# A change to a kernel

A Trainium2 kernel in Tile for eight cores. Each change is traced through the code before it is run; then its result is given, and at the end why.

## The inputs

From the reference program:

~~~python
kernel_name = 'mk_adj_preln_d2_adj_128_77babb'
~~~

The reference program's inputs, by name, type and shape, before any split over the cores:

~~~text
x: bfloat16 [8, 2048, 128]
adj: bfloat16 [2048, 2048]
L0_gnn_Theta1: bfloat16 [640, 128]
L0_gnn_bias: bfloat16 [128]
L1_gnn_w: bfloat16 [128, 128]
L1_gnn_a_src: bfloat16 [128]
L1_gnn_a_dst: bfloat16 [128]
~~~

## The kernel

This version passes the check below.

~~~python
from concourse import mybir, bass, libnrt
A = mybir.AluOpType
AF = mybir.ActivationFunctionType
BF = mybir.dt.bfloat16
F32 = mybir.dt.float32
E = mybir.EngineType
NB = 16
EPS = 1e-5
SAFE = 13.0
def input_shard_spec():
    return {"x": (("core_a", "core_b", "hbm"), None, None)}
def route(arm, dst_rank):
    lg = arm.logical - arm.logical % 8 + dst_rank
    lg %= libnrt.TRN2_NUM_CORES_PER_NODE
    pd = libnrt.logical_to_physical_core_id(lg, arm.node_id_4, trn_type="TRN2")
    ps = arm.pa.phys
    pa = libnrt.PhysicalAddress.from_phys(pd)
    assert pd // 8 == ps // 8
    return pa, libnrt.get_dma_mask_from_physical(ps, pd)
def arrivals(arm, dst_rank):
    n = 0
    base = arm.logical - arm.logical % 8
    pd = libnrt.logical_to_physical_core_id((base + dst_rank) % 128, arm.node_id_4, trn_type="TRN2")
    for r in range(1, 8):
        ps = libnrt.logical_to_physical_core_id((base + r) % 128, arm.node_id_4, trn_type="TRN2")
        n += libnrt.get_dma_mask_from_physical(ps, pd).bit_count()
    return n
def kernel(tc, ins, outs):
    nc = tc.nc
    x, adj = ins["x"], ins["adj"]
    out = outs[0]
    pid = nc.partition_id()
    def rows(ap):
        return ap.rearrange("(c p t) f -> p c t f", c=4, t=4)
    groups = [list(range(8))]
    with tc.sbuf_pool(name="sb", bufs=1) as sb, tc.sbuf_pool(name="wk", bufs=3) as wk, \
            tc.psum_pool(name="pp", bufs=2) as pp:
        xs = sb.tile([128, NB, 128], BF, name="xs")
        adjs = sb.tile([128, NB, 2048], BF, name="adjs")
        a = [adjs[:, k, :] for k in range(NB)]
        a2 = [adjs[:, 2 * k:2 * k + 2, :].rearrange("p a b -> p (a b)") for k in range(NB // 2)]
        th = sb.tile([128, 5, 128], BF, name="th")
        wext = sb.tile([128, 129], BF, name="wext")
        bias = sb.tile([128, 128], BF, name="bias")
        nc.vector.memset(bias[:], 0.0)
        biasb = sb.tile([128, 128], BF, name="biasb")
        one0 = sb.tile([128, 128], BF, name="one0")
        nc.vector.memset(one0[:], 0.0)
        nc.vector.memset(one0[0:1, :], 1.0)
        zer = sb.tile([128, 512], BF, name="zer")
        nc.vector.memset(zer[:], 0.0)
        asd = sb.tile([128, 2, 128], BF, name="asd")
        for c in range(4):
            nc.sync.dma_start(out=xs[:, 4 * c:4 * c + 4, :], in_=rows(x[0])[:, c])
        av = rows(adj)
        for k in range(NB):
            if k < NB - 1:
                nc.sync.dma_start(out=a[k], in_=av[:, k // 4, k % 4])
            else:
                for q in range(4):
                    nc.sync.dma_start(out=a[k][:, 512 * q:512 * q + 512], in_=av[:, k // 4, k % 4, 512 * q:512 * q + 512])
            if k == 2:
                nc.sync.dma_start(out=bias[0:1, :], in_=ins["L0_gnn_bias"].rearrange("(a f) -> a f", a=1))
                nc.sync.dma_start(out=th[:], in_=ins["L0_gnn_Theta1"].rearrange("(m f) o -> f m o", m=5))
        nc.sync.dma_start(out=wext[:, 0:128], in_=ins["L1_gnn_w"][:, :])
        nc.sync.dma_start(out=asd[:, 0, :], in_=ins["L1_gnn_a_src"].rearrange("(a f) -> a f", a=1).to_broadcast([128, 128]))
        nc.sync.dma_start(out=asd[:, 1, :], in_=ins["L1_gnn_a_dst"].rearrange("(a f) -> a f", a=1).to_broadcast([128, 128]))
        evt = sb.tile([128, 8, 512], BF, name="evt")
        idn = sb.tile([128, 128], BF, name="idn")
        nc.gpsimd.memset(idn[:], 0.0)
        nc.gpsimd.affine_select(out=idn[:], in_=idn[:], pattern=[[-1, 128]], compare_op=A.not_equal,
                                fill=1.0, base=0, channel_multiplier=1)
        mone = sb.tile([128, 1], F32, name="mone")
        nc.gpsimd.memset(mone[:], -1.0)
        epst = sb.tile([128, 1], F32, name="epst")
        nc.gpsimd.memset(epst[:], EPS)
        def layernorm(src, dst, nd):
            n = src.shape[1]
            st = wk.tile([128, 4, 6], F32, name="st")
            mv = wk.tile([128, 4, 2], F32, name="mv")
            for t in range(n):
                nc.vector.bn_stats(st[:, t, :], src[:, t, :])
                nc.vector.bn_aggr(mv[:, t, :], st[:, t, :])
            rs = wk.tile([128, 4], F32, name="rs")
            nc.scalar.activation(rs[:, 0:n], mv[:, 0:n, 1], AF.Ln, bias=epst[:])
            nc.scalar.activation(rs[:, 0:n], rs[:, 0:n], AF.Exp, scale=-0.5)
            if nd < n:
                nm = wk.tile([128, 4], F32, name="nm")
                nc.vector.scalar_tensor_tensor(nm[:, nd:n], mv[:, nd:n, 0], -1.0, rs[:, nd:n], A.mult, A.mult)
            if nd:
                tmp = wk.tile([128, 4, 128], BF, name="lnt", bufs=1)
                for t in range(nd):
                    nc.vector.tensor_scalar(tmp[:, t, :], src[:, t, :], mv[:, t, 0:1], rs[:, t:t + 1], A.subtract, A.mult)
                nc.vector.tensor_scalar(dst[:, 0:nd, :], tmp[:, 0:nd, :], 0.0, None, A.max)
            for t in range(nd, n):
                nc.scalar.activation(dst[:, t, :], src[:, t, :], AF.Relu, bias=nm[:, t:t + 1], scale=rs[:, t:t + 1])
        nc.scalar.preload_act_table_set("natural_log_exp_and_others")
        h0 = [sb.tile([128, 4, 128], BF, name=f"h0_{c}") for c in range(4)]
        h0T = [sb.tile([128, 8, 128], BF, name=f"h0T_{c}") for c in range(2)]
        with tc.manual_schedule(engines={mybir.EngineType.Activation}):
            for c in range(4):
                layernorm(xs[:, 4 * c:4 * c + 4, :], h0[c][:], 4 if c == 0 else 2)
        t24 = wk.tile([128, 128], F32, name="t24", bufs=1)
        nc.vector.tensor_tensor(t24[:], th[:, 2, :], th[:, 4, :], A.add)
        thA = sb.tile([128, 128], BF, name="thA")
        nc.vector.tensor_tensor(thA[:], th[:, 0, :], t24[:], A.subtract)
        thB = sb.tile([128, 128], BF, name="thB")
        nc.vector.tensor_tensor(thB[:], th[:, 1, :], th[:, 3, :], A.add)
        thC = sb.tile([128, 128], BF, name="thC")
        nc.vector.tensor_scalar(thC[:], t24[:], 2.0, None, A.mult)
        mB = [sb.tile([128, 4, NB, 128], BF, name=f"mB{jc}") for jc in range(4)]
        wv = [a[k].rearrange("p (c q t) -> p c t q", c=4, t=4) for k in range(NB)]
        p1T = [sb.tile([128, 512], BF, name=f"p1T{c}") for c in range(4)]
        p1v = [p1T[c][:].rearrange("p (q t) -> p t q", t=4) for c in range(4)]
        xb = sb.tile([128, NB, 128], BF, name="xb")
        with tc.psum_pool(name="p1", bufs=1) as p1:
            acc = [p1.tile([128, 512], F32, name=f"acc{q}") for q in range(4)]
            for w in range(10):
                nc.tensor.matmul(acc[w % 4][:], lhsT=zer[:, 0:128], rhs=zer[:], start=True, stop=True)
            ms = tc.manual_schedule(engines={E.PE, E.DVE, E.Activation, E.Pool})
            Z = h0
            pz = [None] * 4
            def zB(c):
                pz[c] = pp.tile([128, 4, 128], F32, name=f"pz{c}", tag="pz" if c < 2 else "pt")
                for t in range(4):
                    nc.tensor.matmul(pz[c][:, t, :], lhsT=h0T[c // 2][:, 4 * (c % 2) + t, :], rhs=thB[:], start=(t == 0), stop=False,
                                     skip_group_check=True)
            mo = sb.tile([128, 4, 8, 128], BF, name="mo")
            par, sub = pid % 2, pid // 2
            def maskT(g):
                pt = pp.tile([128, 4, 2, 128], BF, name="pt")
                for m in range(2):
                    own = adjs[:, bass.ds(4 * g + 2 * m + par, 1), :].rearrange("p a (c q t) -> p c t (a q)", c=4, t=4)
                    for jc in range(4):
                        nc.tensor.transpose(pt[:, jc, m, :], own[:, jc, bass.ds(sub, 1), :].rearrange("p a q -> p (a q)"), idn[:])
                nc.vector.tensor_scalar(mo[:, :, 2 * g:2 * g + 2, :], pt[:], 0.0, None, A.is_gt)
            for k in range(NB):
                if k == NB - 1:
                    ms.__enter__()
                for q in range(4):
                    nc.tensor.matmul(acc[q][:], lhsT=h0[k // 4][:, k % 4, :], rhs=a[k][:, 512 * q:512 * q + 512],
                                     start=(k == 0), stop=(k == NB - 1))
                if k in (3, 7, 11):
                    maskT(k // 4)
                if k in (4, 5):
                    h = k - 4
                    pt = pp.tile([128, 8, 128], BF, name="pt")
                    for j in range(8):
                        nc.tensor.transpose(pt[:, j, :], h0[2 * h + j // 4][:, j % 4, :], idn[:])
                    nc.scalar.copy(h0T[h][:], pt[:])
                if k == 5:
                    px = pp.tile([128, 128], F32, name="pb", tag="pz")
                    nc.tensor.matmul(px[:], lhsT=one0[:], rhs=bias[:], start=True, stop=True)
                    nc.vector.tensor_copy(biasb[:], px[:])
                if k in (6, 7, 8, 9):
                    c = k - 6
                    px = pp.tile([128, 4, 128], F32, name="px", tag="pz")
                    for t in range(4):
                        nc.tensor.matmul(px[:, t, :], lhsT=h0T[c // 2][:, 4 * (c % 2) + t, :], rhs=thA[:], start=(t == 0), stop=True,
                                         skip_group_check=True)
                    for t in range(4):
                        nc.vector.tensor_tensor(xb[:, 4 * c + t, :], px[:, t, :], biasb[:], A.add)
                if k in (10, 11, 12, 13):
                    zB(k - 10)
            def zC(c, ev):
                for t in range(4):
                    nc.tensor.matmul(pz[c][:, t, :], lhsT=p1v[c][:, t, :], rhs=thC[:], start=False, stop=True,
                                     skip_group_check=True)
                if ev:
                    ev(Z[c][:], pz[c][:])
                else:
                    nc.vector.tensor_copy(Z[c][:, 0:2, :], pz[c][:, 0:2, :])
                    nc.scalar.copy(Z[c][:, 2:4, :], pz[c][:, 2:4, :])
            cc_cm = tc.collective(replica_groups=groups, shared_outs=[m[:] for m in mB], sems=4)
            cc = cc_cm.__enter__()
            def bcast(jc):
                cc.remote_dma_broadcast_einops(mB[jc][:].rearrange("p j (h m) f -> p (j h) (m f)", h=2),
                                               mo[:, jc].rearrange("p a b -> p (a b)"),
                                               remote_sem=cc.sems[jc], repeat="R p f -> S p R f")
            nc.vector.tensor_copy(p1T[0][:], acc[0][:])
            nc.scalar.copy(p1T[1][:], acc[1][:])
            nc.vector.tensor_copy(p1T[2][:], acc[2][:])
            nc.scalar.copy(p1T[3][:, 0:256], acc[3][:, 0:256])
            zC(0, nc.scalar.copy)
            nc.vector.tensor_copy(p1T[3][:, 256:512], acc[3][:, 256:512])
            zC(1, nc.vector.tensor_copy)
            zC(2, nc.scalar.copy)
            zC(3, None)
        wa = sb.tile([128, 2], F32, name="wa")
        wsb = sb.tile([128, 128], BF, name="wsb")
        wsq = sb.tile([128, 4], BF, name="wsq")
        safe = sb.tile([128, 1], F32, name="safe")
        unsafe = sb.tile([128, 1], mybir.dt.int32, name="unsafe")
        flag = []
        def avec():
            for q in range(2):
                tmp = wk.tile([128, 128], F32, name="wtmp", bufs=1)
                nc.vector.tensor_tensor(tmp[:], wext[:, 0:128], asd[:, q, :], A.mult)
                nc.vector.reduce_sum(wa[:, q:q + 1], tmp[:], axis=mybir.AxisListType.X)
            nc.vector.memset(wsb[:], 1.0)
            nc.vector.tensor_tensor(wsq[:, 0:2], wa[:], wa[:], A.mult)
        def guard():
            pf = pp.tile([128, 2], F32, name="pf", tag="pt")
            nc.tensor.matmul(pf[:], lhsT=wsb[:], rhs=wsq[:, 0:2], start=True, stop=True)
            nc.vector.reduce_sum(safe[:], pf[:], axis=mybir.AxisListType.X)
            nc.vector.tensor_scalar(safe[:], safe[:], SAFE, None, A.is_le)
            nc.vector.tensor_scalar(unsafe[:], safe[:], -1.0, 1.0, A.mult, A.add)
            nc.vector.tensor_scalar(wa[:], wa[:], safe[:], None, A.mult)
            nc.vector.tensor_scalar(wext[:, 0:128], wext[:, 0:128], safe[:], None, A.mult)
            nc.vector.tensor_copy(wext[:, 128:129], wa[:, 1:2])
            nc.vector.tensor_scalar(wsb[:], wsb[:], wa[:, 0:1], None, A.mult)
        x1all = sb.tile([128, NB, 128], F32, name="x1")
        x1 = [x1all[:, 4 * c:4 * c + 4, :] for c in range(4)]
        hh = [sb.tile([128, 4, 129], BF, name=f"hh{c}") for c in range(4)]
        dq = [sb.tile([128, 4], F32, name=f"dq{c}") for c in range(4)]
        dv = [sb.tile([128, 4], F32, name=f"dv{c}") for c in range(4)]
        r = sb.tile([128, 4, 512], BF, name="r")
        h2T = [p1T[c][:].rearrange("p (a b) -> p a b", a=4) for c in range(4)]
        pzs, lns, sd = {}, {}, {}
        order = [[(u, k) for u in range(2) for k in range(17)],
                 [(u, k) for ks in (range(12), range(12, 17)) for u in range(2) for k in ks]]
        def hop2(g, lo, hi):
            c, h = g // 2, g % 2
            if lo == 0:
                pzs[g] = pp.tile([128, 2, 128], F32, name="pz")
            for n, (u, k) in list(enumerate(order[g == 0]))[lo:hi]:
                t = 2 * h + u
                o = pzs[g][:, u, :]
                if k < NB:
                    nc.tensor.matmul(o, lhsT=wv[k][:, c, t, :], rhs=Z[k // 4][:, k % 4, :], start=(n == 0), stop=False, skip_group_check=True)
                else:
                    nc.tensor.matmul(o, lhsT=idn[:], rhs=xb[:, 4 * c + t, :], start=False, stop=True, skip_group_check=True)
        def xv(g):
            return x1[g // 2][:, 2 * (g % 2):2 * (g % 2) + 2, :]
        def post1(g):
            nc.vector.scalar_tensor_tensor(xv(g), pzs[g][:], 0.0, xs[:, 2 * g:2 * g + 2, :], A.max, A.add)
            st = wk.tile([128, 4, 6], F32, name="st")
            mv = wk.tile([128, 4, 2], F32, name="mv")
            for t in range(2):
                nc.vector.bn_stats(st[:, t, :], xv(g)[:, t, :])
            for t in range(2):
                nc.vector.bn_aggr(mv[:, t, :], st[:, t, :])
            rs = wk.tile([128, 4], F32, name="rs")
            lns[g] = mv, rs
        def post1b(g):
            mv, rs = lns[g]
            nc.scalar.activation(rs[:, 0:2], mv[:, 0:2, 1], AF.Ln, bias=epst[:])
            nc.scalar.activation(rs[:, 0:2], rs[:, 0:2], AF.Exp, scale=-0.5)
        def post2(g):
            mv, rs = lns[g]
            nm = wk.tile([128, 4], F32, name="nm")
            nc.vector.scalar_tensor_tensor(nm[:, 0:2], mv[:, 0:2, 0], -1.0, rs[:, 0:2], A.mult, A.mult)
            h2 = wk.tile([128, 2, 128], BF, name="h2", bufs=3)
            for t in range(2):
                nc.scalar.activation(h2[:, t, :], xv(g)[:, t, :], AF.Relu, bias=nm[:, t:t + 1], scale=rs[:, t:t + 1])
            lns[g] = h2
        def post3(g):
            c, h = g // 2, g % 2
            pt = pp.tile([128, 2, 128], BF, name="pt")
            for t in range(2):
                nc.tensor.transpose(pt[:, t, :], lns[g][:, t, :], idn[:])
            nc.scalar.copy(h2T[c][:, 2 * h:2 * h + 2, :], pt[:])
        def post4(g, between=None):
            c, h = g // 2, g % 2
            b = slice(2 * h, 2 * h + 2)
            ps = pp.tile([128, 258], F32, name="ps", tag="pt")
            for t in range(2):
                nc.tensor.matmul(ps[:, 256 + t:257 + t], lhsT=h2T[c][:, 2 * h + t, :], rhs=wext[:, 128:129], start=True, stop=True)
            nc.tensor.matmul(ps[:, 0:256], lhsT=wsb[:], rhs=h2T[c][:, b, :].rearrange("p a b -> p (a b)"), start=True, stop=True)
            if between:
                between()
            ph = pp.tile([128, 2, 128], F32, name="ph", tag="pt")
            for t in range(2):
                nc.tensor.matmul(ph[:, t, :], lhsT=h2T[c][:, 2 * h + t, :], rhs=wext[:, 0:128], start=True, stop=True)
            nc.scalar.activation(dq[c][:, b], ps[:, 256:258], AF.Exp, scale=0.8)
            nc.scalar.activation(r[:, c].rearrange("p (h m q) -> p m h q", h=2, m=2)[:, h], ps[:, 0:256].rearrange("p (h q) -> p h q", h=2),
                                 AF.Exp, scale=0.8)
            nc.scalar.activation(dv[c][:, b], ps[:, 256:258], AF.Exp, scale=0.2)
            sd[g] = ph
        def post5(g, act=False):
            c, h = g // 2, g % 2
            for t in range(2):
                o, v = hh[c][:, 2 * h + t, 0:128], dv[c][:, 2 * h + t:2 * h + t + 1]
                if act or t == 1:
                    nc.scalar.activation(o, sd[g][:, t, :], AF.Copy, scale=v)
                else:
                    nc.vector.tensor_scalar(o, sd[g][:, t, :], v, None, A.mult)
            nc.scalar.copy(hh[c][:, 2 * h:2 * h + 2, 128], dv[c][:, 2 * h:2 * h + 2])
        spare = [evt[:].rearrange("p a b -> p (a b)")]
        def ts(jc, ics, b0=0, b1=4, h=None):
            ni = len(ics)
            if h is None:
                if ni == 2:
                    tt = spare.pop()
                else:
                    tt = wk.tile([128, 2048], BF, name="tt", bufs=3)[:]
                tt = tt[:, 0:2048 * ni].rearrange("p (n j f) -> p n j f", n=ni, j=4)
                h = {"tt": tt}
                for n, ic in enumerate(ics):
                    h[ic] = (mB[jc][:].rearrange("p j (h c m) f -> p c j h (m f)", h=2, c=4)[:, ic],
                             tt[:, n].rearrange("p j (h f) -> p j h f", h=2))
            for t in range(b0, b1):
                nc.vector.tensor_scalar(h["tt"][:, :, t, :], r[:, ics[0]:ics[-1] + 1, :], dq[jc][:, t:t + 1], 1.0, A.mult, A.max)
            return h
        zed = {}
        def zs(jc, ics, b0=0, b1=4, h=None):
            h = ts(jc, ics, 0, 0) if h is None else h
            for t in range(b0, b1):
                nc.scalar.activation(h["tt"][:, :, t, :], r[:, ics[0]:ics[-1] + 1, :],
                                     AF.Relu, scale=dq[jc][:, t:t + 1], bias=mone[:])
            for ic in ics:
                zed[jc, ic] = h[ic][1]
            return h
        def tm(h, ic, eng=None, b=slice(0, 4), z=False, i=slice(0, 256)):
            m, w = h[ic][0][:, b, :, i], h[ic][1][:, b, :, i]
            (eng or nc.vector).tensor_tensor(w if z else m, m, w, A.mult)
        def P(jc, jb, ic, ib):
            return mB[jc][:, jb, 8 * (ib % 2) + 2 * ic + ib // 2, :]
        pg = {}
        done = {}
        def gat(ic, jcs, p2, half=(0, 1)):
            if ic not in pg:
                pool, tag = [(p2, "pg0"), (p2, "pg1"), (pp, "pz"), (pp, "pt")][ic]
                pg[ic] = [pool.tile([128, 2, 129], F32, name=f"pg{ic}_{h}", tag=tag) for h in range(2)]
                done[ic] = [0, 0]
            for jc in jcs:
                jc, z = jc if isinstance(jc, tuple) else (jc, False)
                for h in half:
                    done[ic][h] += 1
                for jb in range(4):
                    for t in range(4):
                        if t // 2 in half:
                            n = done[ic][t // 2]
                            nc.tensor.matmul(pg[ic][t // 2][:, t % 2, :], lhsT=zed[jc, ic][:, jb, t % 2, 128 * (t // 2):128 * (t // 2) + 128] if z else P(jc, jb, ic, t),
                                             rhs=hh[jc][:, jb, :], start=(n == 1 and jb == 0 and t % 2 == 0),
                                             stop=(n == (4, 4, 5, 6)[ic] and jb == 3), skip_group_check=True)
        res = {}
        tmps, rcs = {}, {}
        def fin1(ic, hs=None):
            if ic not in tmps:
                tmps[ic] = wk.tile([128, 4, 128], F32, name="fint", bufs=1)
                rcs[ic] = wk.tile([128, 4], F32, name="rc")
            rc = rcs[ic]
            for h in range(2) if hs is None else [hs]:
                nc.vector.reciprocal(rc[:, 2 * h:2 * h + 2], pg[ic][h][:, :, 128])
                for t in range(2):
                    b = 2 * h + t
                    nc.scalar.activation(tmps[ic][:, b, :], pg[ic][h][:, t, 0:128], AF.Copy, scale=rc[:, b:b + 1])
        def slow():
            wide = a2
            d, e = [wide[k].bitcast(F32) for k in range(2)]
            ng, ar = wide[2][:, 0:2048], wide[2][:, 2048:4096]
            hs = wide[3][:, 0:2048].rearrange("p (k f) -> p k f", f=128)
            pe = wide[3][:, 2048:4096]
            pT = wide[4][:, 0:2048].rearrange("p (k f) -> p k f", f=128)
            w0, wr, ones = [wide[4][:, 2048 + 128 * n:2176 + 128 * n] for n in range(3)]
            aa = wide[4][:, 2432:2688].rearrange("p (q f) -> p q f", q=2)
            ws = wide[4][:, 2688:2689]
            v2 = wide[4][:, 2816:4096].bitcast(F32)
            tmp, wv2, sc, mx = v2[:, 0:128], v2[:, 128:130], v2[:, 130:130 + NB], v2[:, 150:152]
            nc.sync.dma_start(out=w0, in_=ins["L1_gnn_w"][:, :])
            for q, n in enumerate(["L1_gnn_a_src", "L1_gnn_a_dst"]):
                nc.sync.dma_start(out=aa[:, q, :], in_=ins[n].rearrange("(a f) -> a f", a=1).to_broadcast([128, 128]))
                nc.vector.tensor_tensor(tmp, w0, aa[:, q, :], A.mult)
                nc.vector.reduce_sum(wv2[:, q:q + 1], tmp, axis=mybir.AxisListType.X)
            nc.vector.tensor_copy(ws, wv2[:, 0:1])
            nc.vector.memset(ones, 1.0)
            nc.vector.tensor_scalar(wr, ones, wv2[:, 1:2], None, A.mult)
            for c in range(4):
                p = pp.tile([128, 4, 128], F32, name="pd", tag="pt")
                nc.tensor.matmul(p[:].rearrange("p a b -> p (a b)"), lhsT=wr, rhs=h2T[c][:, :, :].rearrange("p a b -> p (a b)"), start=True, stop=True)
                nc.vector.tensor_copy(d.rearrange("p (c q t) -> p c t q", c=4, t=4)[:, c], p[:])
                p = pp.tile([128, 4, 128], F32, name="pd", tag="pt")
                for t in range(4):
                    nc.tensor.matmul(p[:, t, :], lhsT=h2T[c][:, t, :], rhs=w0, start=True, stop=True)
                nc.vector.tensor_copy(hs[:, 4 * c:4 * c + 4, :], p[:])
            pv = pe.rearrange("p (c q t) -> p c t q", c=4, t=4)
            p = pp.tile([128, NB], F32, name="pc", tag="pt")
            for k in range(NB):
                nc.tensor.matmul(p[:, k:k + 1], lhsT=h2T[k // 4][:, k % 4, :], rhs=ws, start=(k == 0), stop=True, skip_group_check=True)
            nc.vector.tensor_copy(sc[:, 0:NB], p[:])
            with tc.For_i(0, NB) as k:
                nc.sync.dma_start(out=ar, in_=adj.rearrange("(s t) w -> s t w", t=4)[bass.ds((k // 4) * 128, 128), bass.ds(k % 4, 1), :]
                                  .rearrange("s a w -> s (a w)"))
                nc.vector.tensor_scalar(e, d, sc[:, bass.ds(k, 1)], None, A.add)
                nc.vector.scalar_tensor_tensor(e, e, 0.2, e, A.mult, A.max)
                nc.vector.tensor_scalar(ng, ar, 0.0, -1e38, A.is_le, A.mult)
                nc.vector.tensor_tensor(e, e, ng, A.add)
                nc.vector.reduce_max(mx[:, 0:1], e, axis=mybir.AxisListType.X)
                nc.vector.tensor_scalar(mx[:, 0:1], mx[:, 0:1], -1.0, None, A.mult)
                nc.scalar.activation(pe, e, AF.Exp, bias=mx[:, 0:1])
                nc.vector.reduce_sum(mx[:, 1:2], pe, axis=mybir.AxisListType.X)
                nc.vector.reciprocal(mx[:, 1:2], mx[:, 1:2])
                for b in range(2):
                    p = pp.tile([128, 8, 128], BF, name="pq", tag="pt")
                    for j in range(8):
                        nc.tensor.transpose(p[:, j, :], pv[:, 2 * b + j // 4, j % 4, :], idn[:])
                    nc.vector.tensor_copy(pT[:, 8 * b:8 * b + 8, :], p[:])
                p = pp.tile([128, 128], F32, name="po", tag="pt")
                for j in range(NB):
                    nc.tensor.matmul(p[:], lhsT=pT[:, j, :], rhs=hs[:, j, :], start=(j == 0), stop=(j == NB - 1))
                xk = x1all[:, bass.ds(k, 1), :].rearrange("p a f -> p (a f)")
                nc.vector.scalar_tensor_tensor(xk, p[:], mx[:, 1:2], xk, A.mult, A.add)
        def fin2(ic, h=None):
            if ic not in res:
                res[ic] = wk.tile([128, 4, 128], BF, name="res", bufs=4)
            b = slice(0, 4) if h is None else slice(2 * h, 2 * h + 2)
            nc.vector.tensor_tensor(res[ic][:, b, :], tmps[ic][:, b, :], x1[ic][:, b, :], A.add)
        def fin(ic, h):
            if ic not in res:
                res[ic] = wk.tile([128, 4, 128], BF, name="res", bufs=4)
            rc = wk.tile([128, 4], F32, name="rc")
            nc.vector.reciprocal(rc[:, 0:2], pg[ic][h][:, :, 128])
            for t in range(2):
                b = 2 * h + t
                nc.vector.scalar_tensor_tensor(res[ic][:, b, :], pg[ic][h][:, t, 0:128], rc[:, t:t + 1],
                                               x1[ic][:, b, :], A.mult, A.add)
        ov = out[:, :, :].rearrange("r (c p t) f -> c r p (t f)", c=4, t=4)
        def send(ic, lo=0, hi=4, sem=None):
            sem = ex[0].sems[ic if sem is None else sem]
            lo, hi = 128 * lo, 128 * hi
            src = res[ic][:].rearrange("p a b -> p (a b)")[:, lo:hi]
            for arm in tc.SwitchCoreId([E.Pool], n=256):
                if arm.logical % 8:
                    pa, mask_ = route(arm, 0)
                    ex[0].remote_dma(ev[ic][:, arm.logical % 8, lo:hi], src, remote_sem=sem, pid=pa.pnc, routing_id=pa.rid,
                                     dma_engine_mask=mask_)
                else:
                    if ic == 0:
                        ex[0].wait_entry_barrier(synchronizes=ev)
                    ex[0].wait_inc(sem, arrivals(arm, 0), acquire=[ev[ic][:, 1:8, lo:hi]])
            nc.sync.dma_start(out=ov[ic][0][:, lo:hi], in_=src, cond=pid == 0)
            nc.sync.dma_start(out=ov[ic][1:8, :, lo:hi].rearrange("r p f -> p r f"), in_=ev[ic][:, 1:8, lo:hi], cond=pid == 0)
        ex = []
        ev = [v.rearrange("p (r f) -> p r f", r=8) for v in a2[0:3]] + [evt[:]]
        with tc.psum_pool(name="p2", bufs=2) as p2:
            PL = nc.gpsimd
            hop2(0, 0, 12)
            maskT(3)
            for jc in range(4):
                bcast(jc)
            avec()
            hop2(0, 12, 34)
            H = {}
            def tsq(key, jc, ics, j0, j1):
                for t in range(j0, j1):
                    def f(t=t):
                        H[key] = ts(jc, ics, t, t + 1, H.get(key))
                    yield f
            def arrive(jc):
                return 0, 0, lambda: cc.wait_inc(cc.sems[jc], 16, acquire=[mB[jc][:]])
            queue = [(.26, 1, f) for f in tsq("00", 0, [0], 0, 4)]
            queue += [arrive(0), (0, 1, lambda: tm(H["00"], 0, PL))]
            queue += [(.26, 2, f) for f in tsq("10", 1, [0], 0, 2)]
            queue += [arrive(1), (0, 2, lambda: tm(H["10"], 0, PL, slice(0, 2)))]
            queue += [(.26, 3, f) for f in tsq("10", 1, [0], 2, 4)]
            queue += [(0, 3, lambda: tm(H["10"], 0, PL, slice(2, 4)))]
            queue += [(.26, 3, f) for f in tsq("01", 0, [1], 0, 4)]
            queue += [(0, 3, lambda: tm(H["01"], 1, PL))]
            queue += [(.26, 3, f) for f in tsq("11", 1, [1], 0, 4)]
            queue += [(0, 3, lambda: tm(H["11"], 1, PL, slice(2, 4))), (.57, 3, lambda: tm(H["11"], 1, b=slice(0, 2)))]
            queue += [(.4, 4, f) for f in tsq("2", 2, [0, 1], 0, 2)]
            queue += [(.4, 5, f) for f in tsq("2", 2, [0, 1], 2, 4)]
            queue += [arrive(2), (0, 5, lambda: tm(H["2"], 1, PL))]
            queue += [(.57, 5, lambda b=b: tm(H["2"], 0, b=slice(b, b + 2))) for b in (0, 2)]
            def work(budget, half):
                while queue and queue[0][1] <= half and budget >= queue[0][0] - .05:
                    c, _, f = queue.pop(0)
                    f()
                    budget -= c
            for g in range(7):
                post1(g)
                if g > 0:
                    work(.9 if g < 6 else .6, g - 2)
                    hop2(g + 1, 0, 10)
                    if g == 2:
                        flag.append(nc.values_load(unsafe[0:1, 0:1], min_val=0, max_val=1))
                    post3(g - 1)
                    post1b(g)
                    hop2(g + 1, 10, 20)
                    post4(g - 1)
                    post2(g)
                    work(.35, g - 2)
                    post5(g - 1)
                    hop2(g + 1, 20, 34)
                    if g < 6:
                        work(.6, g - 1)
                else:
                    post1b(g)
                    post2(g)
                    hop2(g + 1, 0, 34)
                    guard()
            post1(7)
            work(.6, 5)
            spare[:0] = a2[3:]
            gat(0, [0], p2)
            post3(6)
            post1b(7)
            gat(0, [1], p2, (0,))
            post4(6)
            post2(7)
            gat(2, [0], p2)
            post3(7)
            gat(0, [1], p2, (1,))
            work(9, 5)
            post4(7, lambda: gat(1, [0], p2, (0,)))
            gat(1, [0], p2, (1,))
            cc.wait_inc(cc.sems[3], 16, acquire=[mB[3][:]])
            post5(6, True)
            post5(7, True)
            gat(0, [2], p2)
            gat(1, [1], p2)
            T3 = ts(3, [0, 1])
            T0 = zs(0, [2, 3])
            tm(T3, 0)
            gat(0, [3], p2)
            tm(T3, 1)
            T1 = ts(1, [2, 3])
            with tc.If(flag[0], preferred_fallthrough_block=True):
                slow()
            fin1(0)
            tm(T1, 2)
            fin2(0)
            tm(T0, 2, PL, slice(0, 2), z=True)
            cc_cm.__exit__(None, None, None)
            cc_cm = tc.collective(replica_groups=groups, shared_outs=ev, sems=6)
            ex.append(cc_cm.__enter__())
            tm(T0, 2, PL, slice(2, 4), z=True)
            gat(1, [2, 3], p2)
            send(0)
            T2 = zs(2, [3])
            T5 = ts(2, [2])
            tm(T0, 3, PL, slice(0, 2), z=True)
            fin1(1)
            gat(3, [0, 2], p2)
            tm(T0, 3, b=slice(2, 4), z=True)
            fin2(1)
            T4 = ts(3, [2, 3])
            tm(T4, 2)
            tm(T5, 2)
            send(1)
            tm(T1, 3, PL, slice(0, 2))
            tm(T1, 3, PL, slice(2, 4))
            gat(2, [1, (0, True)], p2)
            gat(3, [(0, True)], p2, (0,))
            gat(2, [3], p2)
            gat(3, [(0, True)], p2, (1,))
            gat(2, [2], p2, (0,))
            gat(2, [2], p2, (1,))
            tm(T4, 3)
            fin1(2, 0)
            tm(T2, 3, i=slice(0, 128), z=True)
            fin2(2, 0)
            send(2, 0, 2)
            gat(3, [3], p2)
            fin1(2, 1)
            tm(T2, 3, i=slice(128, 256), z=True)
            fin2(2, 1)
            send(2, 2, 4, 5)
            gat(3, [1, (2, True)], p2, (0,))
            gat(3, [1, (2, True)], p2, (1,))
            fin(3, 0)
            send(3, 0, 2)
            fin(3, 1)
            send(3, 2, 4, 4)
        ms.__exit__(None, None, None)
        cc_cm.__exit__(None, None, None)
~~~

## The check

Each version is built for the chip and then run in the instruction-level simulator with its race detector on. The run must end, and the outputs must be finite and agree with the reference within bounds. A version can fail by a data race, a semaphore race, a deadlock, NaN or inf, wrong values, a read of memory that it has not written, or a refusal by the build. The simulator fills memory that was never written with NaN and refuses most reads of bytes that still belong to an earlier tile. Tile gives a tile its slot at its first write; tiles of one tag take their slots in the order in which the code first writes them, while other ready work may be reordered; a deadlock over slots is found when the kernel is built.

## Change 1, to the kernel above

~~~diff
--- before.py
+++ after.py
@@ -287,7 +287,7 @@
                     nc.vector.tensor_scalar(o, sd[g][:, t, :], v, None, A.mult)
             nc.scalar.copy(hh[c][:, 2 * h:2 * h + 2, 128], dv[c][:, 2 * h:2 * h + 2])
         spare = [evt[:].rearrange("p a b -> p (a b)")]
-        def ts(jc, ics, b0=0, b1=4, h=None):
+        def ts(jc, ics, b0=0, b1=4, h=None, sub=None):
             ni = len(ics)
             if h is None:
                 if ni == 2:
@@ -299,8 +299,9 @@
                 for n, ic in enumerate(ics):
                     h[ic] = (mB[jc][:].rearrange("p j (h c m) f -> p c j h (m f)", h=2, c=4)[:, ic],
                              tt[:, n].rearrange("p j (h f) -> p j h f", h=2))
+            n = slice(0, ni) if sub is None else slice(sub, sub + 1)
             for t in range(b0, b1):
-                nc.vector.tensor_scalar(h["tt"][:, :, t, :], r[:, ics[0]:ics[-1] + 1, :], dq[jc][:, t:t + 1], 1.0, A.mult, A.max)
+                nc.vector.tensor_scalar(h["tt"][:, n, t, :], r[:, ics[0]:ics[-1] + 1, :][:, n], dq[jc][:, t:t + 1], 1.0, A.mult, A.max)
             return h
         zed = {}
         def zs(jc, ics, b0=0, b1=4, h=None):
@@ -528,37 +529,38 @@
             tm(T0, 2, PL, slice(2, 4), z=True)
             gat(1, [2, 3], p2)
             send(0)
-            T2 = zs(2, [3])
+            T2 = zs(2, [3], 0, 2)
             T5 = ts(2, [2])
             tm(T0, 3, PL, slice(0, 2), z=True)
             fin1(1)
+            zs(2, [3], 2, 4, T2)
+            tm(T0, 3, b=slice(2, 4), z=True)
             gat(3, [0, 2], p2)
-            tm(T0, 3, b=slice(2, 4), z=True)
+            tm(T5, 2)
+            T4 = ts(3, [2, 3], sub=0)
+            tm(T4, 2)
             fin2(1)
-            T4 = ts(3, [2, 3])
-            tm(T4, 2)
-            tm(T5, 2)
+            ts(3, [2, 3], h=T4, sub=1)
+            tm(T4, 3)
             send(1)
             tm(T1, 3, PL, slice(0, 2))
             tm(T1, 3, PL, slice(2, 4))
             gat(2, [1, (0, True)], p2)
-            gat(3, [(0, True)], p2, (0,))
-            gat(2, [3], p2)
-            gat(3, [(0, True)], p2, (1,))
-            gat(2, [2], p2, (0,))
-            gat(2, [2], p2, (1,))
-            tm(T4, 3)
+            gat(3, [(0, True)], p2)
+            gat(2, [2], p2)
+            gat(2, [3], p2, (0,))
+            gat(2, [3], p2, (1,))
             fin1(2, 0)
             tm(T2, 3, i=slice(0, 128), z=True)
             fin2(2, 0)
             send(2, 0, 2)
-            gat(3, [3], p2)
+            gat(3, [1], p2)
             fin1(2, 1)
             tm(T2, 3, i=slice(128, 256), z=True)
             fin2(2, 1)
             send(2, 2, 4, 5)
-            gat(3, [1, (2, True)], p2, (0,))
-            gat(3, [1, (2, True)], p2, (1,))
+            gat(3, [3, (2, True)], p2, (0,))
+            gat(3, [3, (2, True)], p2, (1,))
             fin(3, 0)
             send(3, 0, 2)
             fin(3, 1)
~~~

### Trace

1. Hunks in order.
- `ts` gains `sub=None`. The local name `sub` covers the outer `sub = pid // 2` inside `ts` only.
- `n = slice(0, ni) if sub is None else slice(sub, sub + 1)` then indexes `h["tt"]` and `r`.
- Tail: `T2` is built in two ScalarE parts, with `fin1(1)` between them.
- Tail: `tm(T5, 2)`, `T4` and `fin2(1)` change places on DVE. `T4` is built in halves, each followed by its `tm`.
- Tail: the `gat` calls for ic 2 and ic 3 are reordered on PE, touching `pg[2]` (tag `pz`), `pg[3]` (tag `pt`) and `done`.
- Pool calls, `send` arguments and semaphores are untouched.

2. Does the new indexing give legal, equal shapes?
- With ni=2 and sub=0, `h["tt"]` is [128, 2, 4, 512], so `[:, 0:1, t, :]` is [128, 1, 512].
- `r[:, 2:4, :][:, 0:1]` is [128, 1, 512], which is ic 2. With sub=1 the slice 1:2 gives ic 3.
- With sub=None the slice is 0:ni on both sides, as before.
- The earlier `for n, ic in enumerate(ics)` uses `n` before it is rebound, so the rebinding harms nothing.
- Callers `tsq` and `zs` pass at most five positional arguments. Both operands are bf16 in SBUF and start at partition 0.

3. `T2`: is every byte written before it is read?
- `zs(2, [3], 0, 2)` calls `ts(2, [3], 0, 0)`. That takes a `tt` tile and writes nothing; ScalarE then writes j=0 and j=1.
- `zs(2, [3], 2, 4, T2)` writes j=2 and j=3 into the same handle and sets `zed[2, 3]` again to the same view.
- The readers `tm(T2, 3, i=...)` come much later in the code and cover all four j, so the bytes are there.

4. Slots of tag `tt`, bufs=3. First writes in order: "00", "10", "01", "11", `T2`, `T5`.
- `T2`'s first write (ScalarE, t=0) still precedes `T5`'s in code.
- "11" takes the place of "00", `T2` that of "10", and `T5` that of "01".
- The tiles they replace are last read by `tm(H[...])` calls, all issued before the tail. `T2` is held to the end, but no seventh `tt` tile is asked for. No wait here points forward.

5. Spare buffers.
- `H["2"]` pops `evt`; `T3` pops `a2[7]`, `T0` `a2[6]`, `T1` `a2[5]`, `T4` `a2[4]`.
- The second `T4` call passes `h=T4`, so it skips `spare.pop()`.
- `slow()` uses `a2[4]` too, but its If block lies earlier in the code than `T4`'s first write. The ev buffers are `a2[0:3]` and `evt`, so none is `T4`'s.

6. `T4` halves against their products.
- `tm(T4, 2)` reads `tt[:, 0]`, written by the sub=0 loop at t=0..3.
- `tm(T4, 3)` reads `tt[:, 1]`, written by the sub=1 loop. Each half is complete before its reader in the code, and Tile puts a semaphore on the read-after-write.
- The Trainium skill's page on VectorE says back-to-back order does not itself make such a read safe; here Tile tracks the dependency, since both sides go through the tile `adjs`.

7. Raw mask or weighted mask, reader by reader. A `z=True` product leaves mB alone; a plain one overwrites it.
- `gat(3, [0, 2])` needs raw mB[0] and mB[2] at ic 3. `tm(T0, 3)` and `tm(T2, 3)` are z products, and `tm(T5, 2)` overwrites only ic 2 of mB[2]. The `c` index of `"p j (h c m) f -> p c j h (m f)"` keeps ic 2 and ic 3 disjoint, so moving `tm(T5, 2)` is harmless.
- `gat(2, [2])` needs weighted mB[2], ic 2: `tm(T5, 2)` is now well before it.
- `gat(2, [3])` needs `tm(T4, 2)`, which precedes it.
- `gat(3, [1])` needs `tm(T1, 3, PL, ...)` in both halves, both issued after `send(1)` and before this `gat`.
- `gat(3, [3, (2, True)], p2, (0,))` needs `tm(T4, 3)` and the `slice(0, 128)` part of `tm(T2, 3)`, and the `(1,)` call needs its `slice(128, 256)` part; all three precede them.
- `gat(3, [(0, True)])` needs `tm(T0, 3)` from Pool (j 0:2) and DVE (j 2:4); both precede it.

8. Accumulation counts against `(4, 4, 5, 6)`.
- ic 2, each half: [0]=1, [1]=2, (0,T)=3, [2]=4, [3]=5. Stop falls at 5.
- ic 3, each half: [0]=1, [2]=2, (0,T)=3, [1]=4, [3]=5, (2,T)=6. Stop falls at 6.
- Every term appears once. For jc 0 and jc 2 at ic 3, mask plus mask·relu(x−1) equals mask·max(x, 1).
- The start flag appears only at n=1, jb=0, t even. Each `pg` tile is 2·129·4 = 1032 bytes, in its own bank; t odd finds cleared bits and overwrites. Per the Trainium skill's PSUM page, one start per bank is a safe form for groups on disjoint columns open at once in it, and it holds here.

9. Does a finish read too early?
- `fin1(2, 0)` reads `pg[2][0]`, whose fifth term is `gat(2, [3], p2, (0,))`, earlier in the code. `fin1(2, 1)` reads `pg[2][1]` after the (1,) call.
- While DVE and ScalarE read `pg[2][0]`, PE writes `pg[2][1]` or `pg[3]`, in other banks.

10. `fint`, bufs=1: `tmps[1]` is first written by `fin1(1)` after `fin2(0)`, and `tmps[2]` by `fin1(2, 0)`, after `fin2(1)` in DVE order. ScalarE's copy in `fin1(2, 0)` waits on `fin2(1)`, which waits only on `fin1(1)`'s copies. The chain goes backwards only. `rc` is taken in unchanged order.

11. Can the fixed engine orders form a cycle?
- DVE: `T5`, reciprocals of `fin1(1)`, `tm(T0, 3)`, `tm(T5, 2)`, T4 half, `tm(T4, 2)`, `fin2(1)`, T4 half, `tm(T4, 3)`, reciprocal of `fin1(2, 0)`.
- ScalarE: T2 part, copies of `fin1(1)`, T2 part, copies of `fin1(2, 0)`.
- PE: `gat(1, [2, 3])`, `gat(3, [0, 2])`, then the ic 2 and ic 3 terms.
- Pool: `send(0)`, `tm(T0, 3)`, `send(1)`, `tm(T1, 3)` twice, then the later sends.
- The reciprocal of `fin1(1)` needs `gat(1, [2, 3])`, whose products precede it. `send(1)` needs `fin2(1)`, which needs no later Pool work. PE's `gat(3, [1])` waits on Pool, which on core 0 waits for arrivals at `send(1)`; the other cores' sends wait on nothing core 0 does after the entry barrier. Each wait points to an earlier line of the code, so program order satisfies all of them.

12. Weighing. Shapes, term counts, slots and engine orders all close. The riskiest new access is `tm(T4, 3)` on a tile filled in halves; `ts(3, [2, 3], h=T4, sub=1)` closes it by filling all four t of the second half first. The forecast is a pass.

Verdict before the run: it passes the check (chance of passing: 94 in 100).

### Result

The version passed the check.

## Why change 1 passed

A near version read memory that it had not written, or went out of bounds:

~~~text
concourse.bass_interp.WorkerFailure: Worker process crashed during simulation: 3 (exit code 1), 4 (exit code 1), 5 (exit code 1), 6 (exit code 1), 7 (exit code 1), 8 (exit code 1)
Worker 3 raised RuntimeError: Attempt to read data for sbuf tensor evt_151 (id: 15) accessed memory that's partially uninitialized
(The other workers' errors are in this exception's `raised`, and on stderr.)
~~~

From that version to this one:

~~~diff
--- before.py
+++ after.py
@@ -288,5 +288,5 @@
             nc.scalar.copy(hh[c][:, 2 * h:2 * h + 2, 128], dv[c][:, 2 * h:2 * h + 2])
         spare = [evt[:].rearrange("p a b -> p (a b)")]
-        def ts(jc, ics, b0=0, b1=4, h=None, n=None):
+        def ts(jc, ics, b0=0, b1=4, h=None, sub=None):
             ni = len(ics)
             if h is None:
@@ -300,5 +300,5 @@
                     h[ic] = (mB[jc][:].rearrange("p j (h c m) f -> p c j h (m f)", h=2, c=4)[:, ic],
                              tt[:, n].rearrange("p j (h f) -> p j h f", h=2))
-            n = slice(0, ni) if n is None else slice(n, n + 1)
+            n = slice(0, ni) if sub is None else slice(sub, sub + 1)
             for t in range(b0, b1):
                 nc.vector.tensor_scalar(h["tt"][:, n, t, :], r[:, ics[0]:ics[-1] + 1, :][:, n], dq[jc][:, t:t + 1], 1.0, A.mult, A.max)
@@ -538,8 +538,8 @@
             gat(3, [0, 2], p2)
             tm(T5, 2)
-            T4 = ts(3, [2, 3], n=0)
+            T4 = ts(3, [2, 3], sub=0)
             tm(T4, 2)
             fin2(1)
-            ts(3, [2, 3], h=T4, n=1)
+            ts(3, [2, 3], h=T4, sub=1)
             tm(T4, 3)
             send(1)
~~~

The fragile place is the name of the new argument of `ts`. When `h is None`, `for n, ic in enumerate(ics)` runs before the slice is formed and leaves `n` at `ni - 1`. This version tests a different name: `n = slice(0, ni) if sub is None else slice(sub, sub + 1)`, so a fresh two-part tile gets both parts when no `sub` is passed.

The near version took `n=None` and tested `n is None` after that loop. On a first call with `ics` of two, `n` was 1, so only the second part was written. For `H["2"]`, held in `evt`, the first `tsq` call (t=0) then skips ic 0; later calls pass `h`, skip the loop and fill both parts for t=1 to 3. ic 0, j=0 stays unwritten. The message names `evt_151` as partially uninitialized; the read is likely `tm(H["2"], 0, b=slice(b, b + 2))` with b=0, since `tm(H["2"], 1, PL)` reads only ic 1.

`T3` would have lost ic 0 likewise, and `T1` and `T4` ic 2 (in `T4` even the passed `n=0` was overwritten by the loop), but they lie in `adjs`, already written by the loads, so no unwritten read would show there (not run). The rule comes from the code (Python rebinding) and the message.

Elsewhere each product still precedes its `gat`, and the counts reach 5 and 6.

On a chip. No chip run of this version is shown, and a pass in the simulator leaves that open.

The trace in hindsight. Step 2 decided it: it saw that `n` is bound by the loop and then rebound from `sub`. Step 12 named the `T4` halves as riskiest, while the near run broke at `evt`.

Step 11 is false in "which on core 0 waits for arrivals at `send(1)`": `cc.wait_inc` without `block_collective=True` executes nothing here and holds no engine, so Pool goes straight on to `tm(T1, 3, PL, ...)`; later accesses to the acquired `ev` slices wait.

Step 10 is false in "which waits only on `fin1(1)`'s copies": `fin2(1)` also reads `x1[1]` and stands on DVE behind `tm(T4, 2)`. The order still points backwards.

Recounted and right: slots, spare pops, 1032 bytes, terms 5 and 6. The pass settles the doubts about slots and cycles for this build.

To carry over. When a helper gains an optional argument, check that no loop or assignment inside it rebinds that name before the `is None` test, and run by hand the callers that rely on the default, on both the fresh-tile and the passed-handle path.
